# A change to a kernel

A Trainium2 kernel in Tile. Each change is traced through the code before it is run; then its result is given, and at the end why.

## The inputs

From the reference program:

~~~python
kernel_name = 'mk_gnn_preln_d4_gnn_r16_e114c2'
~~~

The reference program's inputs, by name, type and shape:

~~~text
x: float32 [6250, 128]
src: int32 [100000]
dst: int32 [100000]
edge_attr_128: float32 [100000, 128]
edge_attr_3: float32 [100000, 3]
edge_weight: float32 [100000]
L0_gnn_W_self: float32 [128, 128]
L0_gnn_W_neigh: float32 [128, 128]
L0_gnn_bias: float32 [128]
L1_gnn_W1: float32 [128, 128]
L1_gnn_b1: float32 [128]
L1_gnn_W2: float32 [128, 128]
L1_gnn_b2: float32 [128]
L1_gnn_W3: float32 [128, 128]
L1_gnn_b3: float32 [128]
L2_gnn_W_agg: float32 [3, 128, 128]
L2_gnn_W_root: float32 [3, 128, 128]
L2_gnn_b: float32 [3, 128]
L3_gnn_W1: float32 [128, 128]
L3_gnn_as1: float32 [128]
L3_gnn_ad1: float32 [128]
L3_gnn_We1: float32 [3, 128]
L3_gnn_ae1: float32 [128]
L3_gnn_b1: float32 [128]
L3_gnn_g1: float32 [128]
L3_gnn_be1: float32 [128]
L3_gnn_W2: float32 [128, 128]
L3_gnn_as2: float32 [128]
L3_gnn_ad2: float32 [128]
L3_gnn_We2: float32 [3, 128]
L3_gnn_ae2: float32 [128]
L3_gnn_b2: float32 [128]
L3_gnn_g2: float32 [128]
L3_gnn_be2: float32 [128]
L3_gnn_W3: float32 [128, 128]
L3_gnn_as3: float32 [128]
L3_gnn_ad3: float32 [128]
L3_gnn_We3: float32 [3, 128]
L3_gnn_ae3: float32 [128]
L3_gnn_b3: float32 [128]
L3_gnn_g3: float32 [128]
L3_gnn_be3: float32 [128]
~~~

## The kernel

This version passes the check below. Parts that the changes do not touch are left out, as marked.

~~~python
# ... lines 1 to 6 stand in the diff
from concourse._compat import with_exitstack
F32 = mybir.dt.float32
BF16 = mybir.dt.bfloat16
F8 = mybir.dt.float8e4
I32 = mybir.dt.int32
AF = mybir.ActivationFunctionType
OP = mybir.AluOpType
AX = mybir.AxisListType
PSUM = bass.MemoryType.PSUM
DRAM = bass.MemoryType.DRAM
N, D, E = 6250, 128, 100000
P = 125
C = E // P
T = N // P
PS = 112
HI, LO = 98, 64
SKIP = float(1 << 20)
NW, NG, WCAP = 5, 10, 128
# ... lines 25 to 27 left out
P1, C2 = 64, 400
N1, E1 = P1 * T, E - P * C2
R2, T2 = 122, 25
SELF = WCAP - NW
GP, WB = 5, 8
R_MAX = 5.0
@with_exitstack
def kernel_body(ctx: ExitStack, tc: tile.TileContext, a: dict, out: bass.AP):
    nc = tc.nc
    const = ctx.enter_context(tc.tile_pool(name="const", bufs=1))
    dram = ctx.enter_context(tc.tile_pool(name="dram", bufs=1, space=DRAM))
    work = ctx.enter_context(tc.tile_pool(name="work", bufs=2))
    def bulk(dst, src, eng=None):
        eng = eng or nc.sync
        eng.dma_start(dst[0:PS], src[0:PS])
        eng.dma_start(dst[PS:], src[PS:])
    def gather(dst, table, idx):
        nc.gpsimd.indirect_dma_start(
            out=dst, out_offset=None, in_=table,
            in_offset=bass.IndirectOffsetOnAxis(ap=idx, axis=0))
# ... lines 48 to 56 left out
    def tt(o, x, y, op):
        nc.vector.tensor_tensor(o, x, y, op)
# ... lines 59 to 65 left out
    def column(ap):
        return bass.AP(tensor=ap.tensor, offset=ap.offset, ap=[[1, 128], [1, 1]])
    def row(ap):
        return bass.AP(tensor=ap.tensor, offset=ap.offset, ap=[[128, 1], [1, 128]])
    def edges(ap, c0, n, width):
        return bass.AP(tensor=ap.tensor, offset=ap.offset + c0 * width,
                       ap=[[C * width, P], [1, n * width]])
    def nodes(ap, t0, n, width):
        return bass.AP(tensor=ap.tensor, offset=ap.offset + t0 * width,
                       ap=[[T * width, P], [1, n * width]])
# ... lines 76 to 88 left out
    given = edge_pool.enter_context(tc.tile_pool(name="given", bufs=1))
# ... lines 90 to 108 left out
    first = const.tile([P, 1], F32)
# ... lines 110 to 112 left out
    turn = {}
    def in_turn(instructions):
        for ins in instructions:
            ins = ins.ins
            if ins.engine in turn:
                tc.add_manual_dep(ins, turn[ins.engine], mybir.DependencyInfo(
                    mybir.DependencyClass.NoSync, mybir.DependencyReason.DATA), reason="in turn")
            turn[ins.engine] = ins.name
    def transpose(o, i):
        nc.tensor.transpose(o, i, ident[: i.shape[0], : i.shape[0]])
# ... lines 123 to 130 left out
        with tc.tile_pool(name="ord", bufs=1) as pool:
# ... lines 132 to 143 left out
        with tc.tile_pool(name="sort", bufs=1) as pool, tc.tile_pool(name="sort2", bufs=2) as pool2, \
# ... lines 145 to 169 left out
                at = pool.tile([P, HI], F32, name="at")
# ... lines 171 to 193 left out
    se_dram = dram.tile([SE, 2], I32)
# ... lines 195 to 208 left out
        with tc.tile_pool(name="st", bufs=1) as st, tc.tile_pool(name="st2", bufs=2) as st2, \
# ... lines 210 to 291 left out
        with tc.tile_pool(name="me", bufs=1) as pool, tc.tile_pool(name="me_ps", bufs=1, space=PSUM) as ps:
# ... lines 293 to 298 left out
        with tc.tile_pool(name="irr", bufs=1) as pool, tc.tile_pool(name="irr_ps", bufs=1, space=PSUM) as ps:
# ... lines 300 to 319 left out
        with tc.tile_pool(name="nd", bufs=1) as pool, tc.tile_pool(name="nd_ps", bufs=1, space=PSUM) as ps:
# ... lines 321 to 339 left out
    def layer_norm(h_sb, t0, n, at=None, as_power=False, x=None):
        at = t0 if at is None else at
# ... lines 342 to 362 left out
        for c0 in range(0, C, NB):
            rows = pool.tile([P, NB, D], F32, name="rows", bufs=3)
# ... lines 365 to 385 left out
            agg = pool.tile([P, 2, D], F32, name="agg", bufs=4)
# ... lines 387 to 414 left out
        turn = pool.tile([P, C], F32, name="turn")
# ... lines 416 to 426 left out
        nc.scalar.activation(cut, turn, AF.Sin, bias=quarter, scale=-2.0 * math.pi)
# ... lines 428 to 433 left out
        with tc.tile_pool(name="sf", bufs=1) as pool, tc.tile_pool(name="sf_ps", bufs=2, space=PSUM) as ps:
# ... lines 435 to 446 left out
        nc.scalar.dma_start(raw, bass.AP(tensor=ap.tensor, offset=ap.offset, ap=[[0, 3], [1, 128]]))
        part = [pool.tile([3, 128], BF16, name=f"{name}_part{k}") for k in range(3)]
        rows = pool.tile([3, 128], F32, name=name + "_rows")
# ... lines 450 to 478 left out
        for c0 in range(0, C, NB):
            rows = pool.tile([P, NB, D], F32, name="rows", bufs=3)
            ea = pool.tile([P, NB, D], F32, name="ea", bufs=3)
# ... lines 482 to 521 left out
    def filter_in_order(table, hist, src_all, wp, pool, ps, tails):
        NB, HB, DB = 8, 4, 16
        delta = R_MAX / (D - 1)
        fresh, neg_center, w1, w2, _, _ = filter_consts(wp)
# ... lines 526 to 533 left out
        if last_table:
            tc.add_manual_dep(start.ins, last_table[-1].ins.name, mybir.DependencyInfo(
# ... lines 536 to 554 left out
                rows = pool.tile([128, NB, D], F32, name="rows", bufs=4)
                ea = pool.tile([P, NB, D], F32, name="ea", bufs=4)
# ... lines 557 to 600 left out
        steps = C // HB
# ... lines 602 to 632 left out
            agg = pool.tile([128, 2, D], F32, name="agg", bufs=4)
# ... lines 634 to 687 left out
    def save_inv():
        with tc.tile_pool(name="si", bufs=1) as pool, tc.tile_pool(name="si_ps", bufs=1, space=PSUM) as ps:
# ... lines 690 to 694 left out
    def load_inv(g, pool):
        inv = pool.tile([128, NW, P], F32, name="inv")
# ... lines 697 to 703 left out
    def windows(pool, hi_t, id_t):
        with tc.tile_pool(name="wn", bufs=1) as wn, tc.tile_pool(name="wn_ps", bufs=2, space=PSUM) as ps:
            starts = s_raw.rearrange("p (g k) -> p g k", k=NW)
            at = wn.tile([P, NG], F32)
# ... lines 708 to 710 left out
            src = wn.tile([P, NG, WCAP], I32)
            blocks = bass.AP(tensor=a["src"].tensor, offset=a["src"].offset, ap=[[1, E], [1, 1]])
# ... lines 713 to 752 left out
    def build_adj(g, h, flat, pool, ps, hi_t, id_t, slots_b):
        q0, q1 = HALVES[h]
        n_q = q1 - q0
        adj = flat[:, :T * NW * n_q].rearrange("p (l k q) -> p k l q", l=T, k=NW)
# ... lines 757 to 770 left out
    def new_parts(pool, on_act=False):
        parts = pool.tile([128, T, 3, D], BF16, name="parts")
# ... lines 773 to 778 left out
    def split(parts, t0, n, h, pool, bufs=2):
# ... lines 780 to 782 left out
        nc.scalar.activation(parts[:P, t0:t0 + n, 1, :], r, AF.Copy)
        tt(parts[:P, t0:t0 + n, 2, :], r, parts[:P, t0:t0 + n, 1, :], OP.subtract)
    def norm_split(parts, h_t, pool, ps):
        for t0 in range(0, T, NW):
            h = pool.tile([P, NW, D], F32, name="h_norm")
            layer_norm(h, t0, NW, 0)
            split(parts, t0, NW, h, pool)
            turn_rows(h_t, t0, h, ps)
    def product_steps(parts, adj, g, h, agg, inv, ps):
        q0, q1 = HALVES[h]
        n = NW * (q1 - q0)
        o = ps.tile([128, NW * 64], F32, name="o", bufs=2)
        for l in range(T):
            for s in range(3):
                yield nc.tensor.matmul(o[:, :n], lhsT=parts[:, l, s, :], rhs=adj(l), start=(l == 0 and s == 0),
                                       stop=(l == T - 1 and s == 2))
        tt(agg[:, :, q0:q1], o[:, :n].rearrange("f (k q) -> f k q", k=NW), inv[:, :, q0:q1], OP.mult)
    def node_terms(h_t, agg, g, w_agg, w_self, bias, out_t, func, rows, ps):
        on_pe = []
        for k0, k1 in CHUNKS:
            y = ps.tile([128, 3, 128], F32, name="nt", bufs=2).rearrange("f k p -> f (k p)")[:, :(k1 - k0) * P]
            for n, (w, x) in enumerate(((w_self, h_t[:, NW * g + k0:NW * g + k1, :]), (w_agg, agg[:, k0:k1, :]))):
                on_pe.append(nc.tensor.matmul(y, lhsT=w, rhs=x.rearrange("f k p -> f (k p)"), start=n == 0, stop=n == 1))
            nc.scalar.activation(out_t[:, k0:k1, :].rearrange("f k p -> f (k p)"), y, func, bias=bias, scale=1.0)
        yield on_pe
        for k0, k1 in CHUNKS:
            r = ps.tile([128, 3, 128], F32, name="nt", bufs=2)[:P, :k1 - k0, :]
# ... lines 810 to 840 stand in the diff
        pieces = []
        for i in range(2):
# ... lines 843 to 850 stand in the diff
        for i in range(2):
            for h, (q0, q1) in enumerate(HALVES):
# ... lines 853 to 859 stand in the diff
        with tc.tile_pool(name="again", bufs=1) as tmp:
            load_edges(tmp, "dst_i")
            dst_f = tmp.tile([P, C], F32, name="dst_f")
            nc.vector.tensor_copy(dst_f, ed.dst_i)
            find_same(pool, dst_f)
    def regular():
# ... lines 866 to 870 left out
        bulk(x_sb.rearrange("p t f -> p (t f)"), nodes(a["x"], 0, T, D))
        with tc.tile_pool(name="r0", bufs=1) as wp:
# ... lines 873 to 876 left out
            with tc.tile_pool(name="r0w_ps", bufs=1, space=PSUM) as ps:
                w_s = weight_t(wp, ps, "w_s", a["L0_gnn_W_self"])
                w_n = weight_t(wp, ps, "w_n", a["L0_gnn_W_neigh"])
            bias = load(wp, "bias", column(a["L0_gnn_bias"]), [128, 1])
            with tc.tile_pool(name="r0i", bufs=1) as pool:
# ... lines 882 to 884 left out
            parts = new_parts(wp)
            h_t = wp.tile([128, T, P], F32, name="h_t")
            with tc.tile_pool(name="r0s", bufs=2) as pool, tc.tile_pool(name="r0s_ps", bufs=1, space=PSUM) as ps:
                norm_split(parts, h_t, pool, ps)
            with tc.tile_pool(name="r0a", bufs=2) as pool, tc.tile_pool(name="r0p", bufs=1, space=PSUM) as ps:
                def nodes_of(g, agg):
                    t0 = NW * g
                    y_t = pool.tile([128, NW, P], F32, name="y_t")
                    def rows(k0, k1, y):
                        x = x_sb[:, t0 + k0:t0 + k1, :]
                        stt(x, y, 0.0, x, OP.max, OP.add)
                    yield from node_terms(h_t, agg, g, w_n, w_s, bias, y_t, AF.Identity, rows, ps)
                    bulk(nodes(x_after[0], t0, NW, D), x_sb[:, t0:t0 + NW, :].rearrange("p t f -> p (t f)"))
                    h_n = pool.tile([P, NW, D], F32, name="h_n")
                    layer_norm(h_n, t0, NW, 0)
                    bulk(nodes(table[1], t0, NW, D), h_n.rearrange("p t f -> p (t f)"))
                before, follow, agg = iter(()), iter(()), None
                for g in range(NG):
                    for h in range(2):
                        n = NW * (HALVES[h][1] - HALVES[h][0])
                        flat = pool.tile([128, T * NW * 64], F8, name="adj", bufs=3)
# ... lines 906 to 910 left out
                        if h == 0:
                            if g:
                                follow = nodes_of(g - 1, agg)
                            agg = pool.tile([128, NW, P], F32, name="agg")
                            inv = load_inv(g, pool)
# ... lines 916 to 920 left out
        with tc.tile_pool(name="r1w", bufs=1) as wp:
# ... lines 922 to 929 left out
            with tc.tile_pool(name="r1e", bufs=2) as ep, tc.tile_pool(name="r1ep", bufs=1, space=PSUM) as ps:
                filter_in_order(table[1], hist, src_all, wp, ep, ps, tails)
            with tc.tile_pool(name="r1n", bufs=2) as np_, tc.tile_pool(name="r1p", bufs=1, space=PSUM) as ps:
                prod_fix(hist, np_, ps, tails)
        lt = Late(late.enter_context(tc.tile_pool(name="late", bufs=1)))
        h_t = lt.y_t
        with tc.tile_pool(name="r2x", bufs=2) as xp, tc.tile_pool(name="r2w", bufs=1) as wp, \
                tc.tile_pool(name="r2a", bufs=2) as pool, tc.tile_pool(name="r2p", bufs=1, space=PSUM) as ps:
            parts = [new_parts(xp, on_act=True)]
# ... lines 939 to 941 left out
            def nodes_of(i, g, agg):
                t0 = NW * g
                own = h_t[:, t0:t0 + NW, :]
                if i < 2:
                    yield from node_terms(h_t, agg, g, w_a[i], w_r[i], bias[i], own, AF.Relu, lambda k0, k1, y: split(
                        parts[i + 1], t0 + k0, k1 - k0, y, pool), ps)
                    return
                x = pool.tile([P, NW, D], F32, name="x_g")
                bulk(x.rearrange("p t f -> p (t f)"), nodes(x_after[1], t0, NW, D))
                yield from node_terms(h_t, agg, g, w_a[i], w_r[i], bias[i], own, AF.Identity, lambda k0, k1, y: tt(
                    x[:, k0:k1, :], y, x[:, k0:k1, :], OP.add), ps)
                bulk(nodes(x_dram, t0, NW, D), x.rearrange("p t f -> p (t f)"))
                h = pool.tile([P, NW, D], F32, name="h_g", bufs=1)
                layer_norm(h, 0, NW, 0, x=x)
                yield turn_rows(h_t, t0, h, ps)
            def units():
                for i in range(3):
                    if i < 2:
                        parts.append(new_parts(xp))
                    for g in range(NG):
                        inv = load_inv(g, pool)
                        agg = pool.tile([128, NW, P], F32, name="agg")
                        if i == g == 0:
                            first = [product_steps(parts[0], adj, 0, h, agg, inv, ps)
                                     for h, adj in enumerate(read_both(pool))]
                            with tc.tile_pool(name="r1tw", bufs=1) as nw, tc.tile_pool(name="r1t", bufs=2) as np_, \
                                    tc.tile_pool(name="r1tp", bufs=1, space=PSUM) as nps:
                                w3 = load(nw, "w3", a["L1_gnn_W3"], [128, 128])
                                b3 = row_parts(nw, "b3", a["L1_gnn_b3"])
                                for n, on_pe in enumerate(prod_columns(hist, node_row, w3, b3, parts[0], h_t, np_, nps, ps)):
                                    in_turn(on_pe)
                                    if n:
                                        for p in first:
# ... lines 975 to 990 stand in the diff
            for i in range(3):
                attention_split(i, lt)
        late.close()
    W = D + 2
# ... lines 995 to 997 left out
    gtable = [dram.tile([N, W], F32, name=f"gtable{i}") for i in range(3)]
    ghist = dram.tile([E, W], F32, name="ghist")
    x_dram = dram.tile([N, D], F32, name="x_dram")
    hot_dram = [dram.tile([128, 128 * 128], BF16, name=f"hot{g}") for g in range(GP)]
    hot_t_dram = [dram.tile([128, 128 * 128], BF16, name=f"hot_t{g}") for g in range(GP)]
    col_dram = [dram.tile([128, 128 * T], BF16, name=f"col{g}") for g in range(GP)]
    of_dram = [dram.tile([128, NW * WCAP], BF16, name=f"of{g}") for g in range(GP)]
    node_dram = [dram.tile([128, 64 * T * NW], BF16, name=f"node{g}") for g in range(GP)]
    ale_dram = [[dram.tile([128, WCAP], F32, name=f"ale{i}_{g}") for g in range(GP)] for i in range(3)]
    ade_dram = [dram.tile([P * C2, 1], F32, name=f"ade{i}") for i in range(3)]
    part_dram = [dram.tile([128, WCAP], BF16, name=f"part{g}") for g in range(GP)]
    late_hist = dram.tile([P * C2 + 1, W], F32, name="late_hist")
    run_dram = dram.tile([128, T2 * 128], BF16, name="run1")
    first_dram = dram.tile([128, T2 * C2], BF16, name="first1")
    KC = 5
    class Late:
        def __init__(self, pool):
            self.y_t = pool.tile([128, T, P], F32, name="y_t")
            self.src = pool.tile([128, C2], I32, name="l_src")
            self.same = pool.tile([P, C2], F32, name="l_same")
            self.pen = pool.tile([P, C2], F32, name="l_pen")
            self.first = pool.tile([P, 1], I32, name="l_first")
# ... lines 1020 to 1022 left out
            self.end = pool.tile([128, T2], I32, name="l_end")
            self.q = pool.tile([R2, T2], F32, name="l_q")
            self.c = pool.tile([R2, T2], F32, name="l_c")
            self.slot = pool.tile([128, C2], F32, name="l_slot")
            self.id_t = pool.tile([128, GP, 128], F32, name="l_id_t")
            self.vecs = [pool.tile([128, 6], F32, name=f"l_vecs{i}") for i in range(3)]
            self.w_ext = [pool.tile([128, W], F32, name=f"l_w_ext{i}") for i in range(3)]
            self.v = [pool.tile([128, 3], F32, name=f"l_v{i}") for i in range(3)]
            self.e_self = [pool.tile([128, 1], F32, name=f"l_e_self{i}") for i in range(3)]
    def late_run(ap, width):
        return bass.AP(tensor=ap.tensor, offset=ap.offset + E1 * width, ap=[[C2 * width, P], [1, C2 * width]])
    def late_nodes(ap, t0, n, width):
        return bass.AP(tensor=ap.tensor, offset=ap.offset + (N1 + t0) * width, ap=[[T2 * width, R2], [1, n * width]])
    def early_nodes(ap, h, width):
        return bass.AP(tensor=ap.tensor, offset=ap.offset + h * NW * GP * width, ap=[[T * width, P1], [1, NW * GP * width]])
    def floor_div(pool, q, r, x, by):
# ... lines 1039 to 1041 left out
        nc.vector.tensor_copy(q_i, q)
        nc.vector.tensor_copy(q, q_i)
        stt(r, q, -float(by), x, OP.mult, OP.add)
        ts(neg, r, 0.0, OP.is_lt)
# ... lines 1046 to 1078 stand in the diff
            nc.gpsimd.iota(slot_i, pattern=[[1, C2]], base=0, channel_multiplier=0)
            nc.vector.tensor_copy(lt.slot, slot_i)
            nc.vector.memset(lt.src[96:128], 0)
# ... lines 1082 to 1095 stand in the diff
            ts(s_f, nse[:, :, 0], -float(E1), OP.add)
            ts(e_f, nse[:, :, 1], -float(E1), OP.add)
            tt(has_l, e_f, s_f, OP.is_ge)
            floor_div(pool, lt.q, lt.c, s_f, C2)
            off = pool.tile([R2, T2], F32, name="le_off")
            ts(off, has_l, -SKIP, OP.mult, SKIP, OP.add)
            tt(lt.q, lt.q, off, OP.add)
            tt(e_f, e_f, has_l, OP.mult)
# ... lines 1104 to 1127 stand in the diff
            ts(first_l, first, float(C2) / C, OP.mult, float(E1), OP.add)
            inside = pool.tile([P, 2], F32, name="le_in")
            tt(inside[:, 0:1], fse[:, 0:1], first_l, OP.is_lt)
            ts(first_l, first_l, float(C2), OP.add)
            tt(inside[:, 1:2], fse[:, 1:2], first_l, OP.is_lt)
            tt(inside[:, 0:1], inside[:, 0:1], inside[:, 1:2], OP.mult)
# ... lines 1134 to 1153 stand in the diff
                return pool.tile([128, n], F32, name="ee_" + name)
# ... lines 1155 to 1160 stand in the diff
            nc.vector.tensor_copy(rel, nse[:, :, 0])
            ts(rel_end, nse[:, :, 1], 1.0, OP.add)
            nc.vector.tensor_copy(at, rel.rearrange("p (g k) -> p g k", k=NW)[:, :, 0])
            nc.vector.tensor_copy(at_i, at)
            ts(at3_i, at, 3.0, OP.mult)
# ... lines 1166 to 1171 stand in the diff
            own_of = pool.tile([128, NW, NW], BF16, name="ee_own_of")
            own_i = pool.tile([128, NW * NW], I32, name="ee_own_i")
            own_f = f32("own_f", NW * NW)
            nc.gpsimd.iota(own_i, pattern=[[1, NW], [-1, NW]], base=0, channel_multiplier=0)
            nc.vector.tensor_copy(own_f, own_i)
            ts(own_of.rearrange("p k j -> p (k j)"), own_f, 0.0, OP.is_equal)
# ... lines 1178 to 1183 left out
            ts(here[:, 2:3], here[:, 2:3], float(NW * GP), OP.mult)
            lo_i = pool.tile([128, GP * NW], I32, name="ee_lo_i")
            own_lo = f32("own_lo", GP * NW)
            nc.gpsimd.iota(lo_i, pattern=[[1, GP * NW]], base=0, channel_multiplier=0)
            nc.vector.tensor_copy(own_lo, lo_i)
# ... lines 1189 to 1199 stand in the diff
                    n = g * NW + k
                    ts(past, slot, rel[:, n:n + 1], OP.is_ge)
# ... lines 1202 to 1219 stand in the diff
                    ts(ale[:, SELF:], slot[:, 0:NW], 0.0, OP.mult, lt.e_self[i], OP.add)
# ... lines 1221 to 1259 stand in the diff
        with tc.tile_pool(name=f"sw{i}", bufs=1) as wp:
            bias, gamma, beta = (lt.vecs[i][:, k:k + 1] for k in range(3, 6))
            w_ext, e_self = lt.w_ext[i], lt.e_self[i]
            parts = wp.tile([128, 3, T], BF16, name="als_parts")
            late_d = wp.tile([R2, T2], F32, name="late_d")
            early_d = wp.tile([128, GP * NW], F32, name="early_d")
            ade = wp.tile([P, C2], F32, name="ade")
            bulk(ade, bass.AP(tensor=ade_dram[i].tensor, offset=ade_dram[i].offset, ap=[[C2, P], [1, C2]]))
            tails = wp.tile([P, W], F32, name="tails")
            with tc.tile_pool(name=f"sa{i}", bufs=2, side="right") as pool, \
                    tc.tile_pool(name=f"sap{i}", bufs=1, space=PSUM) as ps:
                ald = pool.tile([P, T], F32, name="ald", bufs=1)
                for t0 in range(0, T, 2):
                    y = ps.tile([P, 2, W], F32, name="y", bufs=4)
                    for j in range(2):
                        nc.tensor.matmul(y[:, j, :], lhsT=y_t[:, t0 + j, :], rhs=w_ext, start=True, stop=True)
                    nc.scalar.activation(hst[:, t0:t0 + 2, :D + 1], y[:, :, :D + 1], AF.Copy)
                    nc.vector.tensor_copy(ald[:, t0:t0 + 2], y[:, :, D + 1])
                    if (t0 + 2) % NCK == 0:
                        save_table(table, hst, t0 + 2 - NCK, NCK, W)
                bulk(nodes(own_d, 0, T, 1), ald)
                nc.sync.dma_start(late_d, late_nodes(own_d, 0, T2, 1))
                for h in range(2):
                    nc.sync.dma_start(early_d[h * P1:(h + 1) * P1], early_nodes(own_d, h, 1))
                nc.vector.memset(parts[96:128], 0.0)
# ... lines 1285 to 1292 left out
            with tc.tile_pool(name=f"sm{i}", bufs=2) as pool, tc.tile_pool(name=f"smp{i}", bufs=1, space=PSUM) as ps:
                split_edges(lt, i, table, own_d, bias, parts, early_d, late_d, ade, tails, stats, stats_l, pool, ps)
            with tc.tile_pool(name=f"sb{i}", bufs=2) as pool, tc.tile_pool(name=f"sbp{i}", bufs=2, space=PSUM) as ps:
# ... lines 1296 to 1299 left out
                w0, w1 = N1 / N, 1.0 - N1 / N
# ... lines 1301 to 1324 left out
    def split_edges(lt, i, table, own_d, bias, parts, early_d, late_d, ade, tails, stats, stats_l, pool, ps):
        hst, y_t = lt.hst, lt.y_t
        coef_t = {}
        def source_terms(g, al_s):
            for w0 in range(0, 128, WB):
                hot_t = pool.tile([128, WB, WCAP], BF16, name="hot_t")
                col = pool.tile([128, WB, T], BF16, name="col")
# ... lines 1332 to 1344 left out
        def softmax(g, al_s):
# ... lines 1346 to 1350 left out
            node = pool.tile([128, 2, NW], F32, name="node_w", bufs=1)
# ... lines 1352 to 1386 left out
        def ready(step):
            g, w0 = step // 32, step % 32 * 4
            if w0 % WB == 0:
                lt.hot = pool.tile([128, WB, 128], BF16, name="hot")
# ... lines 1391 to 1424 left out
                all_rows = pool.tile([128, NB, W], F32, name="rows", bufs=3)
# ... lines 1426 to 1464 left out
        def first_terms(al_s):
            XB, HW = 16, 64
            stores = []
            for h in range(2):
                m = pool.tile([128, T, NW, 32], F32, name="m").rearrange("p l k q -> p (l k q)").bitcast(BF16)
                hot_t, col = m[:, :HW * 128], m[:, HW * 128:HW * (128 + T)]
# ... lines 1471 to 1479 left out
            def columns(k):
                col = pool.tile([128, 4, T * NW], F32, name="hot_n", bufs=3)
                col = col.rearrange("p w n -> p (w n)").bitcast(BF16)[:, :KC * C2]
# ... lines 1483 to 1502 left out
            for b in range(8):
                _, hot_t, col = stores[b // 4]
                w0 = b % 4 * XB
# ... lines 1506 to 1527 left out
        traced = nc.cur_bb.bb.instructions
        n0 = len(traced)
        steps = GP * 32
# ... lines 1531 to 1541 left out
        for n, _ in enumerate(soft):
# ... lines 1543 to 1547 left out
        before, m = iter(()), None
        for step in range(steps):
# ... lines 1550 to 1560 left out
            if step + 2 < steps:
                hots.append(ready(step + 2))
            for _ in islice(before, 7):
                pass
            nc.scalar.activation(m[:P, :, :, u * 4:u * 4 + 4].rearrange("p l k q -> p k l q"),
                                 cnt[:P, :, :T * NW].rearrange("p w (k l) -> p k l w", k=NW), AF.Copy)
            if g < GP - 1:
                if s < 20:
                    for _ in islice(terms, 2 if s % 5 < 3 else 1):
                        pass
                else:
                    next(soft, None)
            while done < min(200, 10 + (step + 1) * 1.5):
                next(edges_late)
                done += 1
            if done >= 200:
                for _ in islice(edges_late, 2 if done < 206 else 1):
                    done += 1
            if u == 7:
                for _ in before:
                    pass
                before = product(unit, m)
        for _ in before:
# ... lines 1584 to 1596 stand in the diff
        gather_some(fixed, late_hist, lt.fix, P * C2)
        yield
        m_ps = ps.tile([P, P], F32, name="m_ps", tag="misc")
        transpose(m_ps, tails[:, AL:AL + 1].to_broadcast([P, P]))
# ... lines 1601 to 1616 left out
        carry = ps.tile([P, W], F32, name="carry", tag="misc")
# ... lines 1618 to 1629 left out
        all_agg = pool.tile([128, NK, W], F32, name="agg", tag="rows", bufs=3)
        agg = all_agg[:R2]
# ... lines 1632 to 1635 left out
        for _ in range(3):
# ... lines 1637 to 1674 left out
    def attention_layers(h_sb, arm=""):
        with tc.tile_pool(name=f"gat{arm}", bufs=1) as gp:
# ... lines 1677 to 1687 left out
            with tc.tile_pool(name=f"gat0{arm}", bufs=2) as pool, tc.tile_pool(name=f"gat0p{arm}", bufs=1, space=PSUM) as ps:
# ... lines 1689 to 1700 left out
    def attention(i, y_t, hst, ald, ade, tails, mean3, pen_t, slots, ald_dram, gtable, ghist, arm):
        def par(name):
            return a[f"L3_gnn_{name}{i + 1}"]
        with tc.tile_pool(name=f"gw{arm}{i}", bufs=1) as wp:
            vecs = wp.tile([128, 6], F32, name="vecs")
# ... lines 1706 to 1709 left out
            with tc.tile_pool(name=f"ga{arm}{i}", bufs=2) as pool, tc.tile_pool(name=f"gap{arm}{i}", bufs=1, space=PSUM) as ps:
                w_ext = wp.tile([128, W], F32, name="w_ext")
                nc.scalar.dma_start(w_ext[:, :D], par("W"))
                we = load(wp, "we", par("We"), [3, 128])
# ... lines 1714 to 1720 left out
                we_ps = ps.tile([128, 3], F32, name="we_ps")
# ... lines 1722 to 1756 left out
                    rows = pool.tile([P, NB, W], F32, name="rows", bufs=3)
# ... lines 1758 to 1811 left out
                    agg = pool.tile([P, NCK, W], F32, name="agg")
# ... lines 1813 to 1865 left out
        with tc.tile_pool(name="hg", bufs=1) as hp:
# ... lines 1867 to 1872 left out
        with tc.tile_pool(name="l0w", bufs=1) as wp:
# ... lines 1874 to 1887 left out
        with tc.tile_pool(name="l1w", bufs=1) as wp:
# ... lines 1889 to 1934 left out
        with tc.tile_pool(name="given_g", bufs=1) as pool:
# ... lines 1936 to 1964 left out
~~~

## The check

Each version is built for the chip and then run in the instruction-level simulator with its race detector on. The run must end, and the outputs must be finite and agree with the reference within bounds. A version can fail by a data race, a semaphore race, a deadlock, NaN or inf, wrong values, a read of memory that it has not written, or a refusal by the build. The simulator fills memory that was never written with NaN and refuses most reads of bytes that still belong to an earlier tile. Tile gives a tile its slot at its first write; tiles of one tag take their slots in the order in which the code first writes them, while other ready work may be reordered; a deadlock over slots is found when the kernel is built.

## Change 1, to the kernel above

~~~diff
--- before.py
+++ after.py
@@ -1,6 +1,6 @@
 import math
 from contextlib import ExitStack
-from itertools import islice
+from itertools import chain as chained, islice
 import concourse.bass as bass
 import concourse.tile as tile
 from concourse import mybir
@@ -810,31 +810,57 @@
             on_pe = [nc.tensor.transpose(r[:, k - k0, :], out_t[:, k, :], ident) for k in range(k0, k1)]
             rows(k0, k1, r)
             yield on_pe
-    def woven(units, after=(24, 46, 64, 120)):
-        follow = iter(())
-        for steps, then in units:
-            at = 0
-            for n in after:
-                in_turn(islice(steps, n - at))
-                at = n
-                in_turn(next(follow, ()))
-            in_turn(steps)
-            for piece in follow:
-                in_turn(piece)
+    def woven(units, beside):
+        def none():
+            return iter(())
+        follow, ahead = none(), next(units)
+        traced = nc.cur_bb.bb.instructions
+        n0 = len(traced)
+        while ahead:
+            steps, look, then = ahead
+            ahead = None
+            for at in range(15):
+                for _ in islice(steps, 10 if at < 14 else 11):
+                    pass
+                if at == 0:
+                    ahead = next(units, None)
+                if at in (2, 4, 6, 12):
+                    next(follow, None)
+                if at in (3, 5, 7, 9, 11):
+                    next(beside, None)
+                if 7 <= at < 11:
+                    next(look, None)
+            for _ in steps:
+                pass
+            for _ in follow:
+                pass
             follow = then()
-        for piece in follow:
-            in_turn(piece)
+        for _ in follow:
+            pass
+        for _ in beside:
+            pass
+        chain(traced[n0:])
+    def chain(instructions):
+        last = {}
+        for ins in instructions:
+            if ins.engine in (mybir.EngineType.PE, mybir.EngineType.DVE, mybir.EngineType.Activation):
+                if ins.engine in last:
+                    tc.add_manual_dep(ins, last[ins.engine], mybir.DependencyInfo(
+                        mybir.DependencyClass.NoSync, mybir.DependencyReason.DATA), reason="in turn")
+                last[ins.engine] = ins.name
     few = const.tile([128, 1], F32)
     nc.vector.memset(few, 1.0 - MANY)
     def check_counts(piece, at, pass_, pool):
         if at % 3 != pass_:
             return
+        yield
         n = piece.shape[1] // 4
         for i in range(4):
             over = pool.tile([128, 2000], BF16, name="over", bufs=1)
             sums = pool.tile([128, 1], F32, name="over_sum")
             nc.scalar.activation(over[:, :n], piece[:, i * n:(i + 1) * n], AF.Relu, bias=few, scale=1.0, accum_out=sums)
             tt(many, many, sums, OP.max)
+            yield
     def read_adj(g, h, pool, turn_):
         q0, q1 = HALVES[h]
         n, half_t = NW * (q1 - q0), T // 2
@@ -843,8 +869,10 @@
             piece = pool.tile([128, half_t * NW * 64], F8, name="piece", bufs=4)
             nc.sync.dma_start(piece[:, :half_t * n], adj_dram[g][h][:, i * half_t * n:(i + 1) * half_t * n])
             pieces.append(piece)
-            check_counts(piece[:, :half_t * n], 2 * (2 * g + h) + i, turn_, pool)
-        return lambda l: pieces[l // half_t][:, l % half_t * n:(l % half_t + 1) * n]
+        look = chained(*(check_counts(piece[:, :half_t * n], 2 * (2 * g + h) + i, turn_, pool)
+                         for i, piece in enumerate(pieces)))
+        next(look, None)
+        return look, lambda l: pieces[l // half_t][:, l % half_t * n:(l % half_t + 1) * n]
     def read_both(pool):
         half_t = T // 2
         pieces = {}
@@ -853,7 +881,8 @@
                 n = NW * (q1 - q0)
                 pieces[h, i] = piece = pool.tile([128, half_t * NW * 64], F8, name="piece", bufs=4)
                 nc.sync.dma_start(piece[:, :half_t * n], adj_dram[0][h][:, i * half_t * n:(i + 1) * half_t * n])
-                check_counts(piece[:, :half_t * n], 2 * h + i, 0, pool)
+                for _ in check_counts(piece[:, :half_t * n], 2 * h + i, 0, pool):
+                    pass
         return [lambda l, h=h, n=NW * (q1 - q0): pieces[h, l // half_t][:, l % half_t * n:(l % half_t + 1) * n]
                 for h, (q0, q1) in enumerate(HALVES)]
     def again(pool):
@@ -975,16 +1004,17 @@
                                             in_turn(islice(p, 3 * NW))
                                 for p in first:
                                     in_turn(p)
-                            yield iter(()), lambda: nodes_of(0, 0, agg)
+                            yield iter(()), iter(()), lambda agg=agg: nodes_of(0, 0, agg)
                             continue
-                        yield product_steps(parts[i], read_adj(g, 0, pool, i), g, 0, agg, inv, ps), lambda: iter(())
-                        yield (product_steps(parts[i], read_adj(g, 1, pool, i), g, 1, agg, inv, ps),
-                               lambda i=i, g=g, agg=agg: nodes_of(i, g, agg))
-                    if i == 0:
-                        attention_weights(lt)
-                        late_edges(lt)
-                        early_edges(lt)
-            woven(units())
+                        for h in range(2):
+                            look, adj = read_adj(g, h, pool, i)
+                            yield (product_steps(parts[i], adj, g, h, agg, inv, ps), look,
+                                   (lambda i=i, g=g, agg=agg: nodes_of(i, g, agg)) if h else lambda: iter(()))
+            def beside():
+                yield from attention_weights(lt)
+                yield from late_edges(lt)
+                yield from early_edges(lt)
+            woven(units(), beside())
         with tc.tile_pool(name="l3", bufs=1) as gp:
             lt.hst = gp.tile([P, T, W], F32, name="hst")
             nc.vector.memset(lt.hst[:, :, ONE], 1.0)
@@ -1046,33 +1076,42 @@
         tt(q, q, neg, OP.subtract)
         stt(r, neg, float(by), r, OP.mult, OP.add)
     def attention_weights(lt):
-        with tc.tile_pool(name="aw", bufs=1) as pool, tc.tile_pool(name="aw_ps", bufs=1, space=PSUM) as ps:
+        with tc.tile_pool(name="aw", bufs=3) as pool, tc.tile_pool(name="aw_ps", bufs=1, space=PSUM) as ps:
+            wes = []
             for i in range(3):
                 def par(name):
                     return a[f"L3_gnn_{name}{i + 1}"]
-                vecs, w_ext, v = lt.vecs[i], lt.w_ext[i], lt.v[i]
                 for k, name in enumerate(("as", "ad", "ae", "b", "g", "be")):
-                    nc.scalar.dma_start(vecs[:, k:k + 1], column(par(name)))
-                nc.scalar.dma_start(w_ext[:, :D], par("W"))
+                    nc.scalar.dma_start(lt.vecs[i][:, k:k + 1], column(par(name)))
+                nc.scalar.dma_start(lt.w_ext[i][:, :D], par("W"))
                 we = pool.tile([3, 128], F32, name="aw_we")
                 nc.scalar.dma_start(we, par("We"))
+                wes.append(we)
+            yield
+            yield
+            for i in range(3):
+                vecs, w_ext, v = lt.vecs[i], lt.w_ext[i], lt.v[i]
                 w_ps = ps.tile([128, 128], F32, name="aw_ps", tag="once")
                 transpose(w_ps, w_ext[:, :D])
                 w_t = pool.tile([128, 128], F32, name="aw_w_t")
                 nc.vector.tensor_copy(w_t, w_ps)
+                yield
                 a_ps = ps.tile([128, 2], F32, name="aw_a_ps", tag="once")
                 nc.tensor.matmul(a_ps, lhsT=w_t, rhs=vecs[:, 0:2], start=True, stop=True)
                 nc.vector.tensor_copy(w_ext[:, D:W], a_ps)
+                yield
                 we_ps = ps.tile([128, 3], F32, name="aw_we_ps", tag="once")
-                transpose(we_ps, we)
+                transpose(we_ps, wes[i])
                 we_t = pool.tile([128, 3], F32, name="aw_we_t")
                 nc.vector.tensor_copy(we_t, we_ps)
+                yield
                 v_ps = ps.tile([128, 3], F32, name="aw_v_ps", tag="once")
                 nc.tensor.matmul(v_ps, lhsT=vecs[:, 2:3].to_broadcast([128, 128]), rhs=we_t, start=True, stop=True)
                 nc.vector.tensor_copy(v, v_ps)
                 mv = pool.tile([128, 3], F32, name="aw_mv")
                 tt(mv, mean_all, v, OP.mult)
                 nc.vector.tensor_reduce(lt.e_self[i], mv, AX.X, OP.add)
+                yield
     def late_edges(lt):
         with tc.tile_pool(name="le", bufs=1) as pool, tc.tile_pool(name="le_ps", bufs=1, space=PSUM) as ps:
             slot_i = pool.tile([128, C2], I32, name="le_slot")
@@ -1082,14 +1121,27 @@
             bulk(lt.src[:P], late_run(a["src"], 1))
             dst_i = pool.tile([P, C2], I32, name="le_dst")
             bulk(dst_i, late_run(a["dst"], 1))
+            nse = pool.tile([R2, T2, 2], I32, name="le_nse")
+            nc.sync.dma_start(nse.rearrange("p t k -> p (t k)"), late_nodes(se_dram, 0, T2, 2))
+            HC = C2 // 2
+            ea3s = []
+            for c0 in range(0, C2, HC):
+                ea3 = pool.tile([P, HC, 3], F32, name="le_ea3", bufs=2)
+                bulk(ea3.rearrange("p c k -> p (c k)"), bass.AP(
+                    tensor=a["edge_attr_3"].tensor, offset=a["edge_attr_3"].offset + (E1 + c0) * 3,
+                    ap=[[C2 * 3, P], [1, HC * 3]]))
+                ea3s.append(ea3)
+            yield
+            yield
             dst_f = pool.tile([P, C2], F32, name="le_dst_f")
             nc.vector.tensor_copy(dst_f, dst_i)
             nc.vector.tensor_copy(lt.first, dst_i[:, 0:1])
             nc.vector.memset(lt.same[:, 0:1], 0.0)
             tt(lt.same[:, 1:C2], dst_f[:, 1:C2], dst_f[:, 0:C2 - 1], OP.is_equal)
             ts(lt.pen, lt.same, BIG, OP.mult, -BIG, OP.add)
-            nse = pool.tile([R2, T2, 2], I32, name="le_nse")
-            nc.sync.dma_start(nse.rearrange("p t k -> p (t k)"), late_nodes(se_dram, 0, T2, 2))
+            fse_i = pool.tile([P, 2], I32, name="le_fse_i")
+            gather(fse_i, se_dram, lt.first)
+            yield
             s_f = pool.tile([R2, T2], F32, name="le_s")
             e_f = pool.tile([R2, T2], F32, name="le_e")
             has_l = pool.tile([R2, T2], F32, name="le_has")
@@ -1104,24 +1156,19 @@
             ts(off, has_l, -float(P * C2), OP.mult, float(P * C2), OP.add)
             nc.vector.memset(lt.end[96:128], P * C2)
             tt(lt.end[:R2], e_f, off, OP.add)
+            yield
             none = pool.tile([1, W], F32, name="le_none")
             nc.vector.memset(none, 0.0)
             nc.vector.memset(none[:, AL:AL + 1], -BIG)
             nc.sync.dma_start(late_hist[P * C2:], none)
-            HC = C2 // 2
-            for c0 in range(0, C2, HC):
-                ea3 = pool.tile([P, HC, 3], F32, name="le_ea3")
-                bulk(ea3.rearrange("p c k -> p (c k)"), bass.AP(
-                    tensor=a["edge_attr_3"].tensor, offset=a["edge_attr_3"].offset + (E1 + c0) * 3,
-                    ap=[[C2 * 3, P], [1, HC * 3]]))
+            for c0, ea3 in zip((0, HC), ea3s):
                 for i in range(3):
-                    ale = pool.tile([P, HC], F32, name="le_ale")
+                    ale = pool.tile([P, HC], F32, name="le_ale", bufs=2)
                     ts(ale, ea3[:, :, 0], lt.v[i][:P, 0:1], OP.mult)
                     for k in range(1, 3):
                         stt(ale, ea3[:, :, k], lt.v[i][:P, k:k + 1], ale, OP.mult, OP.add)
                     bulk(bass.AP(tensor=ade_dram[i].tensor, offset=ade_dram[i].offset + c0, ap=[[C2, P], [1, HC]]), ale)
-            fse_i = pool.tile([P, 2], I32, name="le_fse_i")
-            gather(fse_i, se_dram, lt.first)
+                    yield
             fse = pool.tile([P, 3], F32, name="le_fse")
             nc.vector.tensor_copy(fse[:, 0:2], fse_i)
             first_l = pool.tile([P, 1], F32, name="le_first")
@@ -1134,20 +1181,25 @@
             ts(inside[:, 1:2], inside[:, 0:1], -SKIP, OP.mult, SKIP, OP.add)
             ts(fse[:, 2:3], fse[:, 1:2], -float(E1), OP.add)
             stt(lt.fix, fse[:, 2:3], inside[:, 0:1], inside[:, 1:2], OP.mult, OP.add)
+            yield
             for c0 in range(0, T2, KC):
                 runs = pool.tile([128, KC, 128], BF16, name="le_runs")
                 cols = pool.tile([128, KC, C2], BF16, name="le_cols")
                 nc.vector.memset(runs[96:128], 0.0)
                 nc.vector.memset(cols[96:128], 0.0)
                 for c in range(KC):
+                    if c == 3:
+                        yield
                     ts(runs[:R2, c, :], lt.slot[:R2, :128], lt.q[:, c0 + c:c0 + c + 1], OP.is_equal)
                     ts(cols[:R2, c, :], lt.slot[:R2, :], lt.c[:, c0 + c:c0 + c + 1], OP.is_equal)
                 nc.sync.dma_start(run_dram[:, c0 * 128:(c0 + KC) * 128], runs.rearrange("p c j -> p (c j)"))
                 nc.sync.dma_start(first_dram[:, c0 * C2:(c0 + KC) * C2], cols.rearrange("p c j -> p (c j)"))
+                yield
             row_ps = ps.tile([128, P], F32, name="le_row")
             transpose(row_ps, dst_f[:, C2 - 1:C2].to_broadcast([P, 128]))
             stt(lt.flow_t, row_ps[:P, :], dst_f[:, 0:1], lower[:P, :P], OP.is_equal, OP.mult)
             ts(lt.pen_t, lt.flow_t, BIG, OP.mult, -BIG, OP.add)
+            yield
     def early_edges(lt):
         with tc.tile_pool(name="ee", bufs=1) as pool, tc.tile_pool(name="ee_ps", bufs=1, space=PSUM) as ps:
             def f32(name, n):
@@ -1155,6 +1207,8 @@
             nse = pool.tile([128, GP * NW, 2], I32, name="ee_nse")
             for h in range(2):
                 nc.sync.dma_start(nse[h * P1:(h + 1) * P1].rearrange("p t k -> p (t k)"), early_nodes(se_dram, h, 2))
+            yield
+            yield
             rel, rel_end, at = f32("rel", GP * NW), f32("rel_end", GP * NW), f32("at", GP)
             at_i = pool.tile([128, GP], I32, name="ee_at_i")
             at3_i = pool.tile([128, GP], I32, name="ee_at3_i")
@@ -1166,6 +1220,7 @@
             at_all = at[:, :, None].to_broadcast([128, GP, NW])
             for r in (rel, rel_end):
                 tt(r.rearrange("p (g k) -> p g k", k=NW), r.rearrange("p (g k) -> p g k", k=NW), at_all, OP.subtract)
+            yield
             slot = lt.slot[:, :WCAP]
             slot_b = pool.tile([128, T * NW], BF16, name="ee_slot_b")
             nc.vector.tensor_copy(slot_b, lt.slot[:, :T * NW])
@@ -1189,11 +1244,21 @@
             ts(own_lo, own_lo, here[:, 2:3], OP.add)
             blocks = bass.AP(tensor=a["src"].tensor, offset=a["src"].offset, ap=[[1, E], [1, 1]])
             blocks3 = bass.AP(tensor=a["edge_attr_3"].tensor, offset=a["edge_attr_3"].offset, ap=[[1, 3 * E], [1, 1]])
-            for g in range(GP):
-                src = pool.tile([128, WCAP], I32, name="ee_src")
-                ea = pool.tile([128, WCAP * 3], F32, name="ee_ea")
+            def loads(g):
+                src = pool.tile([128, WCAP], I32, name="ee_src", bufs=1)
+                ea = pool.tile([128, WCAP * 3], F32, name="ee_ea", bufs=1)
                 gather(src, blocks, at_i[:, g:g + 1])
                 gather(ea, blocks3, at3_i[:, g:g + 1])
+                return src, ea
+            def rows_of(g, w0):
+                rows = pool.tile([128, WB * WCAP], BF16, name="ee_rows", bufs=2)
+                nc.sync.dma_start(rows, bass.AP(tensor=part_dram[g].tensor, offset=part_dram[g].offset + w0 * WCAP,
+                                                ap=[[0, 128], [1, WB * WCAP]]))
+                return rows
+            given = loads(0)
+            yield
+            for g in range(GP):
+                src, ea = given
                 of = pool.tile([128, NW, WCAP], BF16, name="ee_of")
                 past, place, valid = f32("past", WCAP), f32("place", WCAP), f32("valid", WCAP)
                 for k in range(NW):
@@ -1202,18 +1267,21 @@
                     stt(of[:, k, :], slot, rel_end[:, n:n + 1], past, OP.is_lt, OP.mult)
                 nc.vector.tensor_copy(of[:, :, SELF:], own_of)
                 nc.sync.dma_start(of_dram[g], of.rearrange("p k j -> p (k j)"))
+                yield
                 nc.vector.tensor_copy(valid, of[:, 0, :])
                 nc.vector.memset(place, 0.0)
                 for k in range(1, NW):
                     tt(valid, valid, of[:, k, :], OP.add)
                     stt(place, of[:, k, :], float(k), place, OP.mult, OP.add)
+                yield
                 s_f, hi, lo = f32("s_f", WCAP), f32("hi", WCAP), f32("lo", WCAP)
                 nc.vector.tensor_copy(s_f, src)
                 floor_div(pool, hi, lo, s_f, T)
                 ts(hi[:, SELF:], slot[:, 0:NW], 0.0, OP.mult, here[:, 1:2], OP.add)
                 nc.vector.tensor_copy(lo[:, SELF:], own_lo[:, g * NW:(g + 1) * NW])
+                yield
                 for i in range(3):
-                    ale, v = f32("ale", WCAP), lt.v[i]
+                    ale, v = pool.tile([128, WCAP], F32, name="ee_ale", bufs=2), lt.v[i]
                     ts(ale, ea.rearrange("p (j k) -> p j k", k=3)[:, :, 0], v[:, 0:1], OP.mult)
                     for k in range(1, 3):
                         stt(ale, ea.rearrange("p (j k) -> p j k", k=3)[:, :, k], v[:, k:k + 1], ale, OP.mult, OP.add)
@@ -1221,39 +1289,46 @@
                     ts(past, valid, BIG, OP.mult, -BIG, OP.add)
                     tt(ale, ale, past, OP.add)
                     nc.sync.dma_start(ale_dram[i][g], ale)
+                    yield
                 ts(valid, valid, -256.0, OP.mult, 256.0, OP.add)
                 tt(hi, hi, valid, OP.add)
                 stt(place, place, float(T), lo, OP.mult, OP.add)
                 hi_b = pool.tile([128, WCAP], BF16, name="ee_hi_b")
                 nc.vector.tensor_copy(hi_b, hi)
                 nc.sync.dma_start(part_dram[g], hi_b)
+                if g + 1 < GP:
+                    given = loads(g + 1)
+                yield
                 hi_t = f32("hi_t", 128)
                 lo_t = pool.tile([128, 128], BF16, name="ee_lo_t")
                 for x, x_t in ((hi, hi_t), (lo, lo_t), (place, lt.id_t[:, g, :])):
                     t_ps = ps.tile([128, 128], F32, name="ee_t")
                     transpose(t_ps, x)
                     nc.vector.tensor_copy(x_t, t_ps)
+                    yield
+                rows = rows_of(g, 0)
                 for w0 in range(0, 128, WB):
-                    hot = pool.tile([128, WB, 128], BF16, name="ee_hot", bufs=1)
+                    hot = pool.tile([128, WB, 128], BF16, name="ee_hot", bufs=2)
                     for w in range(WB):
                         ts(hot[:, w, :], slot_b[:, :128], hi_t[:, w0 + w:w0 + w + 1], OP.is_equal)
                     nc.sync.dma_start(hot_dram[g][:, w0 * 128:(w0 + WB) * 128], hot.rearrange("p w h -> p (w h)"))
-                    node = pool.tile([128, WB // 2, T * NW], BF16, name="ee_node", bufs=1)
+                    col = pool.tile([128, WB, T], BF16, name="ee_col", bufs=2)
+                    tt(col, slot_b[:, None, :T].to_broadcast([128, WB, T]),
+                       lo_t[:, w0:w0 + WB, None].to_broadcast([128, WB, T]), OP.is_equal)
+                    nc.sync.dma_start(col_dram[g][:, w0 * T:(w0 + WB) * T], col.rearrange("p w l -> p (w l)"))
+                    yield
+                    node = pool.tile([128, WB // 2, T * NW], BF16, name="ee_node", bufs=2)
                     for w in range(0, WB, 2):
                         n = w0 + w + 1
                         ts(node[:, w // 2, :], slot_b, lt.id_t[:, g, n:n + 1], OP.is_equal)
                     nc.sync.dma_start(node_dram[g][:, w0 // 2 * T * NW:(w0 + WB) // 2 * T * NW],
                                       node.rearrange("p w n -> p (w n)"))
-                    rows = pool.tile([128, WB * WCAP], BF16, name="ee_rows", bufs=1)
-                    nc.sync.dma_start(rows, bass.AP(tensor=part_dram[g].tensor, offset=part_dram[g].offset + w0 * WCAP,
-                                                    ap=[[0, 128], [1, WB * WCAP]]))
-                    hot_t = pool.tile([128, WB * WCAP], BF16, name="ee_hot_t", bufs=1)
+                    hot_t = pool.tile([128, WB * WCAP], BF16, name="ee_hot_t", bufs=2)
                     ts(hot_t, rows, here[:, 0:1], OP.is_equal)
                     nc.sync.dma_start(hot_t_dram[g][:, w0 * 128:(w0 + WB) * 128], hot_t)
-                    col = pool.tile([128, WB, T], BF16, name="ee_col", bufs=1)
-                    tt(col, slot_b[:, None, :T].to_broadcast([128, WB, T]),
-                       lo_t[:, w0:w0 + WB, None].to_broadcast([128, WB, T]), OP.is_equal)
-                    nc.sync.dma_start(col_dram[g][:, w0 * T:(w0 + WB) * T], col.rearrange("p w l -> p (w l)"))
+                    if w0 + WB < 128:
+                        rows = rows_of(g, w0 + WB)
+                    yield
     def attention_split(i, lt):
         y_t, hst = lt.y_t, lt.hst
         table, own_d = gtable[i], ald_dram[i]
@@ -1584,13 +1659,7 @@
             pass
         for _ in edges_late:
             pass
-        chains = {}
-        for ins in traced[n0:]:
-            if ins.engine in (mybir.EngineType.PE, mybir.EngineType.DVE, mybir.EngineType.Activation):
-                if ins.engine in chains:
-                    tc.add_manual_dep(ins, chains[ins.engine], mybir.DependencyInfo(
-                        mybir.DependencyClass.NoSync, mybir.DependencyReason.DATA), reason="in turn")
-                chains[ins.engine] = ins.name
+        chain(traced[n0:])
     def late_fix(lt, tails, pool, ps):
         fixed = pool.tile([P, W], F32, name="fixed", bufs=1)
         nc.vector.memset(fixed, 0.0)
~~~

### Trace

1. Hunks in order.
 - Import: `chain as chained`.
 - `woven(units, beside)`: units now come one ahead, `look` and `beside` are pulled at set points, and `chain(traced[n0:])` links PE, DVE and Activation in trace order.
 - `check_counts` becomes a generator; `read_adj` returns `look, adj`; `read_both` drains the generators.
 - `units`: yields triples; `beside` chains three generators.
 - `attention_weights`: pool `aw` gets bufs=3, and loads come first.
 - `late_edges`: loads come first, `le_ea3` and `le_ale` get bufs=2.
 - `early_edges`: yields, `loads`, `rows_of`, and second slots for `ee_hot`, `ee_col`, `ee_node`, `ee_hot_t`, `ee_rows` and `ee_ale`.
 - `split_edges`: calls `chain`.

2. Names. `chain` is a closure defined before `woven` is called, and `chained` is a separate imported name. `given` in `early_edges` is local, assigned by `given = loads(0)` before the loop reads it. `wes[i]` is filled for three i before the second loop. Closed.

3. Does `look` emit every count? `read_adj` does `next(look, None)`, which stops at the bare `yield` before any instruction. Positions `2 * (2 * g + h) + i` are consecutive for the two pieces, so at most one matches a pass. Then `7 <= at < 11` gives four pulls, emitting i=0..3. All four blocks are counted.

4. Does one unit emit all of its matmuls? `product_steps` yields T*3 = 150 times. Trips 0..13 take 140; trip 14 asks for 11, takes the last 10 and runs into the closing `tt(agg...)`. `follow` gets four pulls and is then drained. Complete.

5. Pool nesting. `r1tw`, `r1t` and `r1tp` open and close inside the first `next(units)`, before `beside` starts. `aw`, `le` and `ee` follow one another in a single generator, drained before `woven` returns. They nest on top of the `r2*` pools. No crossing appears.

6. Pieces: four slots, two per unit. Unit u+1's two are loaded at `at == 0` of unit u, so they take the slots of u-1, whose matmuls and counts are traced already. For u0 the four pieces of `read_both` are consumed inside the first `next(units)`. `agg` of g+1 is first written by the `tt` at the end of unit (g+1,0). By then `nodes_of(g-1)`, the reader of the slot's former tile, is traced. These rings close.

7. What else does the look-ahead pull forward? At i=1 the generator runs `parts.append(new_parts(xp))`. `xp` is `r2x` with bufs=2: `parts[0]` holds slot 0, `parts[1]` slot 1, so `parts[2]` needs the slot of `parts[0]`. The body of `new_parts` is partly left out. Matmuls use `lhsT=parts[:, l, s, :]` over 128 partitions while `split` writes `parts[:P, ...]` only, P=125. Something must therefore fill partitions 125..127, and the helper returning the tile is the likely place. Its `on_act` switch suggests a write on ACT or, by default, on another engine. Which engine is not printed.

8. When is it traced? Unit order: u0 = (0,0) merged, u1 = (0,1,0), ..., u17 = (0,9,0), u18 = (0,9,1), u19 = (1,0,0). Creating u19 happens in u18 at `at == 0`, after 10 of u18's 150 matmuls. The other 140 still read `parts[0]`. The fill of `parts[2]` therefore waits for the release of `parts[0]`, that is, for u18's last matmul, although it is traced before that matmul. In the earlier code u18 had finished tracing by then.

9. Is anything on PE before that last matmul dependent on an instruction after the fill? Count `beside`. `attention_weights` yields 2 + 3*4 = 14. `late_edges` yields 2+1+1+6+1+10+1 = 22, total 36. `early_edges` yields two, then one after `rel`, one after `loads(0)`: 37..40. Each g yields 1+1+1+3+1+3+32 = 42, so g=0 is 41..82 and g=1 is 83..124. The three transposes of g=1 are pieces 8, 9 and 10: pulls 90, 91, 92.

10. Each unit pulls five, so u18 makes pulls 91..95. At `at == 3`, pull 91 emits `transpose(t_ps, x)` for `lo` and its `nc.vector.tensor_copy(x_t, t_ps)`. At `at == 5`, pull 92 emits the transpose for `place`. `ee_ps` has bufs=1, so transpose 92 needs the bank that copy 91 releases. Copy 91 is on DVE, traced after the fill of `parts[2]`.

11. With `chain`, if the fill is on DVE, copy 91 may only come after it. The loop is then: fill waits for u18's last matmul (slot of `parts[0]`); that matmul is after transpose 92 on the PE chain; transpose 92 waits for copy 91; copy 91 is after the fill on the DVE chain. Nothing can break it, since both chains are fixed edges and the slot is released only by all readers. The earlier `in_turn` tied only what was passed to it, and the `early_edges` copies were not passed.

12. If the fill is on ACT, copy 91 is not directly behind it, so this loop would need an ACT link. u18's `look` and `tt(many, many, sums, OP.max)` could supply one: `over` activations are after the fill on ACT, and `tt(many...)` waits for them. For u18, positions are 38 and 39, and 39 % 3 == 0 matches pass 0, so these start at `at == 7`. They come after transpose 92, but pulls 93..95 have no PE work, so that variant may escape. If the fill is on GpSimd, it is outside `chain` and no cycle forms. The printed vector memsets for similar 96:128 padding (`runs`, `cols`, `lt.src`, the later `parts[96:128]`) favour DVE.

13. Remaining places. `ee_src` and `ee_ea` have one slot each: `loads(g + 1)` follows the reads in `s_f` and the three `ale` pieces. `rows_of(g, 0)` follows the store to `part_dram[g]`, through the same DRAM tensor. `ee_rows` has two slots, and the next load follows the `hot_t` read. `aw` has three `we` slots for three loads, and `le_ea3` two for two. Closed.

14. Space. Second slots add about 2+2+2+2+0.8+0.5 KiB to `ee`; the total cannot be formed from the printed lines, so it stays a small risk. PSUM allotments of `aw_ps`, `le_ps` and `ee_ps` are unchanged. GpSimd touches no PSUM in the new lines.

15. Weighing. The strongest fault is the early fill of `parts[2]` in u18, with pulls 91 and 92 closing a cycle through the DVE and PE chains. It is certain if the unprinted fill runs on DVE, and would be found when slots are scheduled. Otherwise the version looks sound. The forecast is a deadlock at build, with the fill's engine as the uncertainty.

Verdict before the run: it deadlocks (chance of passing: 32 in 100).

### Result

The version passed the check. It also gave the right result on a Trainium2 chip.

## Why change 1 passed

A near version read memory that it had not written, or went out of bounds:

~~~text
RuntimeError: Attempt to read data for sbuf tensor agg_22837 (id: 3422) accessed memory that's potentially conflicting with
  - hot_p_10474 (line 759, id: 1073)
  - hot_p_10500 (line 759, id: 1075)
  - hot_p_10526 (line 759, id: 1077)
  - hot_p_10552 (line 759, 
~~~

From that version to this one:

~~~diff
--- before.py
+++ after.py
@@ -1005,5 +1005,5 @@
                                 for p in first:
                                     in_turn(p)
-                            yield iter(()), iter(()), lambda: nodes_of(0, 0, agg)
+                            yield iter(()), iter(()), lambda agg=agg: nodes_of(0, 0, agg)
                             continue
                         for h in range(2):
~~~

The riskiest spot is the merged first unit. `woven` now runs `ahead = next(units, None)` at `at == 0`, and only calls `follow = then()` after that trip loop. So `units()` has already gone on to g=1 and rebound its local `agg` to a fresh `pool.tile`. A Python closure reads a variable when it is called, and a default argument is fixed when the lambda is made. `lambda agg=agg: nodes_of(0, 0, agg)` therefore still holds g=0's tile, which the `tt(agg[:, :, q0:q1], ...)` of both `first` generators wrote.

The near version differs only in that lambda. Its `nodes_of(0, 0, agg)` gets g=1's `agg`, which nothing has written yet: its first write is the `tt` that ends unit (0,1,0). The message says a read of `agg_22837` hit bytes that may belong to `hot_p` tiles. That fits a tile read before its first write, likely by the `node_terms` matmul with `x = agg[:, k0:k1, :]`; the part of the message shown names no reader. The rule on closures is Python's, the order of the calls comes from the code, and the refusal from the message.

The earlier `woven` was safe with the bare lambda: its `for steps, then in units` called `then()` before drawing the next unit.

The trace in hindsight. Step 15 went wrong: it forecast a deadlock that is certain only "if the unprinted fill runs on DVE", an engine that no printed line gives. Step 12 leaned to DVE from `runs`, `cols` and `lt.src`, which are other tiles and settle nothing about `new_parts(xp)`. The pass shows that the assumed cycle does not exist in the built program; which engine does the fill stays unknown. The recount of steps 4, 9 and 10 holds: 150 matmuls, 40 pieces before g=0 of `early_edges`, transposes at pulls 90 to 92, and u18 making 91 to 95.

The place no step visited is `lambda agg=agg: nodes_of(0, 0, agg)`. Step 6 followed the slots of `agg`, and step 7 asked what the look-ahead pulls forward, yet neither asked which `agg` the deferred call sees. The printed `ahead = next(units, None)` ahead of `follow = then()`, together with `agg = pool.tile(...)` in the loop, shows that the default argument is what keeps it right.

To carry over. When a change makes a generator run one item ahead of a deferred call, check each closure it yields: a loop variable not bound as a default argument will name the next item's tile, which may not have been written.
